# A change to a kernel

A Trainium2 kernel in raw Bass for eight cores. Each change is traced through the code before it is run; then its result is given, and at the end why.

## The inputs

The reference program's inputs, by name, type and shape, before any split over the cores:

~~~text
x: float32 [8, 56, 256]
ctx_1024: float32 [8, 1500, 128]
mask_BxS2_bf1: bool [8, 1500]
L0_xattn_Wq: float32 [256, 2048]
L0_xattn_Wk: float32 [128, 2048]
L0_xattn_Wv: float32 [128, 2048]
L0_xattn_Wo: float32 [2048, 256]
L0_xattn_gq: float32 [128]
L0_xattn_gk: float32 [128]
L0_ffn_w_fc: float32 [1024, 256]
L0_ffn_w_proj: float32 [256, 1024]
L1_xattn_Wq: float32 [256, 2048]
L1_xattn_Wk: float32 [128, 1024]
L1_xattn_Wv: float32 [128, 1024]
L1_xattn_Wo: float32 [2048, 256]
L1_ffn_gate_w: float32 [8, 256]
L1_ffn_w_gate: float32 [8, 256, 176]
L1_ffn_w_up: float32 [8, 256, 176]
L1_ffn_w_down: float32 [8, 176, 256]
L1_ffn_sw_gate: float32 [256, 352]
L1_ffn_sw_up: float32 [256, 352]
L1_ffn_sw_down: float32 [352, 256]
~~~

## The kernel

This version passes the check below. Parts that the changes do not touch are left out, as marked.

~~~python
from contextlib import ExitStack
import concourse.bass as bass
from concourse import mybir
ALU = mybir.AluOpType
ACT = mybir.ActivationFunctionType
AX = mybir.AxisListType
F32 = mybir.dt.float32
F16 = mybir.dt.float16
U8 = mybir.dt.uint8
NCORES = 8
T, DM = 56, 256
SK, CD = 1500, 128
H, HD, KV1 = 16, 128, 8
KP, KT = 125, 12
KK = DM // 128
HG = 4
NG = H // HG
QG = HG * T
PAIRS = KT // 2
LEAD = 2
# ... lines 21 to 42 left out
def build(nc, x, xtg, ctxn, ctxt, mask, wq0, wk0, wkt0, wv0, wo0, fct, pjt,
          wq1, wkt1, wvt1, wo1, gu, wd, wd_tail, out):
    with ExitStack() as st:
# ... lines 46 to 92 left out
        VO0 = HG * (HD + DM)
        wv_part = [wv_sb[:, g * HG * HD:(g + 1) * HG * HD] for g in range(NG)]
        wo_part = [vo_region[:, H * HD + g * HG * DM:H * HD + (g + 1) * HG * DM] for g in range(NG)]
        vo_hi = gu_hi_sb[:, :, :, :].rearrange("p w k n -> p (w k n)")
        wv16 = [(vo_hi[:, g * VO0:g * VO0 + HG * HD], low16(wv_part[g])) for g in range(NG)]
        wo16 = [(vo_hi[:, g * VO0 + HG * HD:(g + 1) * VO0], low16(wo_part[g])) for g in range(NG)]
# ... lines 99 to 105 left out
        ctxN = ctxN_rows[0:KP]
        ctxT16 = sb("ctxT16", [128, 2, SK], F16)
        S = sb("S", [KP, 2, KT, QG])
        sq_region = sb("sq_region", [128, 4 * HG * HD])[:, :]
        SQ_EARLY, SQ_LATE = 5, 3
        def squares(j):
            if j < LEAD * PAIRS:
                flat = S[:, :, :, :].rearrange("p b t q -> p (b t q)")
                s = SQ_EARLY - 1 - j % SQ_EARLY
            else:
                flat, s = (sq_region[0:KP], sq_region[0:KP], q_region[0:KP, 2 * H * T:])[j % SQ_LATE], (0, 1, 0)[j % SQ_LATE]
            return flat[:, s * 2 * HG * HD:(s + 1) * 2 * HG * HD].rearrange("p (t n) -> p t n", t=2)
        ktmp = sb("ktmp", [KP, KT, HG])
        ssq = sb("ssq", [KP, NG, KT, HG])
        krstd = sb("krstd", [KP, NG, KT, HG])
        macc = sb("macc", [KP, 2 * QG])
        msp = sb("msp", [KP, QG])
# ... lines 123 to 125 left out
        acT16 = sb("acT16", [128, 2, 2, QG], F16)
        oT16 = sb("oT16", [128, 2, 2, QG], F16)
# ... lines 128 to 139 left out
        mask_u8 = sb("mask_u8", [KP, KT], U8)
        mask_f = sb("mask_f", [KP, KT])
        mbias = sb("mbias", [KP, KT])
# ... lines 143 to 147 left out
        lnv = sb("lnv", [T, 1])
        lnr = sb("lnr", [T, 1])
        amx = sb("amx", [T, 2])
        wsum = sb("wsum", [128, 2])
        gam = sb("gam", [128, 2])
        thr = sb("thr", [128, 2, 2])
        zT16 = sb("zT16", [128, 2, KK, T], F16)
        hbuf = sq_region[0:T, 0:FF]
        hT16 = sb("hT16", [128, 2, FO, T], F16)
        lg, ex, rank = sb("lg", [T, E]), sb("ex", [T, E]), sb("rank", [T, E])
        comb = sb("comb", [T, E])
        rmx, rsm = sb("rmx", [T, 1]), sb("rsm", [T, 1])
        gt, eq, tri = sb("gt", [T, E, E]), sb("eq", [T, E, E]), sb("tri", [T, E, E])
        sel = ff_region[0:E, NHC * DM:NHC * DM + EH // 2].bitcast(F16)
        combT16 = sb("combT16", [E, 2, T], F16)
        sil = sq_region[:, 0:NHC * T].rearrange("p (n t) -> p n t", n=NHC)
        hid = sq_region[:, NHC * T:2 * NHC * T].rearrange("p (n t) -> p n t", n=NHC)
        hid16 = sb("hid16", [128, 2, NHC, T], F16)
        outT = sb("outT", [128, KK, T])
        banks = st.enter_context(nc.psum_tensor("banks", [128, 8, 512], F32))
        KEY_BANKS = ((0, 1, 2, 3), (0, 1))
        def key_bank(i):
            ring = KEY_BANKS[i >= LEAD * KT]
            return bank(ring[i % len(ring)]), len(ring)
        RAW_BANKS = ((2, 3), (0, 2, 3))
        PV_BANKS, MAX_BANK, O_BANK = (4, 5), 6, 7
        QUERY_BANKS = MAX_BANK, O_BANK
        QUERY_PARTS = (((0, H // 2), (H // 2, H)), ((0, HG), (HG, 2 * HG), (2 * HG, H)))
        QUERY_BANKS1, FOLD_BANKS1 = (0, 1, PV_BANKS[1]), (MAX_BANK, O_BANK, PV_BANKS[0])
        FIRST_UNITS = {(0, 0): 1, (0, 2): 2, (1, 0): 3, (1, 1): 4, (1, 2): 5}
        hT_half = [banks[:, b, 0:FO // 2 * T].rearrange("p (o t) -> p o t", t=T) for b in (2, 4)]
        HALVES = ((0, 0), (0, 1), (1, 0))
        def bank(i):
            return banks[:, i, :]
        ld_x, ld_small, ld_mask = sem("ld_x"), sem("ld_small"), sem("ld_mask")
        ld_wk = [sem(f"ld_wk{g}") for g in range(NG)]
        ld_ctxT = [sem(f"ld_ctxT{i}") for i in range(3)]
        ld_wq = [[[sem(f"ld_wq{l}_{i}_{k}") for k in range(KK)] for i in range(2)] for l in range(2)]
        ld_wkT0 = [sem(f"ld_wkT0_{i}") for i in range(2)]
        ld_wkT1, ld_ctxN = sem("ld_wkT1"), sem("ld_ctxN")
        ld_wv, ld_wo = [sem("ld_wv0"), sem("ld_wv1")], [sem("ld_wo0"), sem("ld_wo1")]
        ld_ff = [sem("ld_fc"), sem("ld_pj")]
        ld_gu, ld_wd, stored = [sem("ld_gate"), sem("ld_up")], sem("ld_wd"), sem("stored")
        idz, consts, v_chain, g_chain, low_piece = [sem(n) for n in ("idz", "consts", "v_chain", "g_chain", "low_piece")]
        ln_var, ln_rstd, xn_ready, xnT_ps, xnT_ready = [sem(n) for n in (
            "ln_var", "ln_rstd", "xn_ready", "xnT_ps", "xnT_ready")]
        x_ps = sem("x_ps")
        wkT0_high, wkT0_low = sem("wkT0_high"), sem("wkT0_low")
        wk_hi, wk_lo, ctxT_hi, ctxT_lo = sem("wk_hi"), sem("wk_lo"), sem("ctxT_hi"), sem("ctxT_lo")
        xn_hi, xn_lo, wq_hi, wq_lo_g, wq_lo_v, wkt_hi, wkt_lo, gu_hi, gu_lo, wd_hi, wd_lo = [sem(n) for n in (
            "xn_hi", "xn_lo", "wq_hi_ready", "wq_lo_g", "wq_lo_v", "wkt_hi", "wkt_lo", "gu_hi", "gu_lo", "wd_hi", "wd_lo")]
        g_ready, q_ps, q_sq, qss_ps, q_var, q_ln, q_r0, q_rstd = [sem(n) for n in (
            "g_ready", "q_ps", "q_sq", "qss_ps", "q_var", "q_ln", "q_r0", "q_rstd")]
        qT_hi, qT_lo = sem("qT_hi"), sem("qT_lo")
        qk_ps, qkf_ready, qk_hi, qk_lo = sem("qk_ps"), sem("qkf_ready"), sem("qk_hi"), sem("qk_lo")
        k_ps, k_sq, k_half, k_red, k_var, k_ln, k_r0, k_rstd = [sem(n) for n in (
            "k_ps", "k_sq", "k_half", "k_red", "k_var", "k_ln", "k_r0", "k_rstd")]
        raw, score0, score1, mstep, maccT, mcol_ready, mbc, msp_ready = [sem(n) for n in (
            "raw", "score0", "score1", "mstep", "maccT", "mcol_ready", "mbc", "msp_ready")]
        sub_v, sub_g, exp, pv, ac, acT_ps, acT_ready = [sem(n) for n in (
            "sub_v", "sub_g", "exp", "pv", "ac", "acT_ps", "acT_ready")]
        pv_first, ac_first, acT_ps_first, acT_first, oT_ps_first, oT_first = [sem(n) for n in (
            "pv_first", "ac_first", "acT_ps_first", "acT_first", "oT_ps_first", "oT_first")]
        acT_hi, acT_hi_first, oT_hi, oT_hi_first = [sem(n) for n in ("acT_hi", "acT_hi_first", "oT_hi", "oT_hi_first")]
        wo_high, vo_high, vo_low = sem("wo_high"), sem("vo_high"), sem("vo_low")
        wvo_ps, wvo_copied, wvo_lo = sem("wvo_ps"), sem("wvo_copied"), sem("wvo_lo")
        oT_ps, oT_ready, y_ps, xadd = sem("oT_ps"), sem("oT_ready"), sem("y_ps"), sem("xadd")
        mask_ready, ctx_masked = sem("mask_ready"), sem("ctx_masked")
        wabs, wsum_ps, gam_ready, thr_ready = [sem(n) for n in ("wabs", "wsum_ps", "gam_ready", "thr_ready")]
        tern_neg, tern = sem("tern_neg"), [sem("tern_fc"), sem("tern_pj")]
        z_ready, zT_ps, zT_hi, zT_lo, h_ps, h_act, h_ready, hT_ps, hT_hi, hT_lo, f_ps, f_done = [sem(n) for n in (
            "z_ready", "zT_ps", "zT_hi", "zT_lo", "h_ps", "h_act", "h_ready", "hT_ps", "hT_hi", "hT_lo",
            "f_ps", "f_done")]
        tri_ready, sel_ready, lg_ps, lg_sub, lg_exp, comb_ready, combT_ps, combT_hi, combT_lo = [
            sem(n) for n in ("tri_ready", "sel_ready", "lg_ps", "lg_sub", "lg_exp",
                             "comb_ready", "combT_ps", "combT_hi", "combT_lo")]
        gu_ps, silu, up_copied, wt_ps, hid_ready, hid_hi, hid_lo, ye_ps, out_ready = [sem(n) for n in (
            "gu_ps", "silu", "up_copied", "wt_ps", "hid_ready", "hid_hi", "hid_lo", "ye_ps", "out_ready")]
        def wait_sub(eng, u, c):
            if on_pool(u, c):
# ... lines 228 to 236 stand in the diff
        HQ = QG // 2
        WVO_BANKS = 2, 3, PV_BANKS[1], O_BANK
        X_COLUMNS = 512 - DM
        def projected(k, j=0):
            c = DM + (j * KK + k) * T
            return bank(O_BANK)[:, c:c + T]
        def projections(u):
            return u + 1 + (u + 1) // NG
# ... lines 245 to 253 stand in the diff
        MOE_PARTS = ((N0, NHC), (0, N0))
        MOE_PIECES = ((NEC, NHC), (N0, NEC), (0, N0))
        def chunk_rows(n):
            return LR if n == NHC - 1 else 128
        def by_rows(n0, n1):
            return ((n0, n1 - 1, 128), (n1 - 1, n1, LR)) if n1 == NHC else ((n0, n1, 128),)
        def part_cols(i, n0, n1):
            return slice((n0 - MOE_PARTS[i][0]) * T, (n1 - MOE_PARTS[i][0]) * T)
        UP_BANKS, GATE_BANKS, COMB_BANKS = (0, 2), (1, 3), (6, 7)
        def flat_chunks(t, n0, n1):
            return t[:, n0:n1, :].rearrange("p n t -> p (n t)")
        block = st.enter_context(nc.Block())
        @block.sync
        def _(sp):
            sp.dma_start(x_sb[:, :], x).then_inc(ld_x, 16)
            gw = HG * HD
            sp.dma_start(wk_sb[:, 0:gw], wk0[:, 0:gw]).then_inc(ld_wk[0], 16)
            for i in range(3):
                sp.dma_start(ctxT_sb[:, i * 500:(i + 1) * 500], ctxt[:, i * 500:(i + 1) * 500]).then_inc(ld_ctxT[i], 16)
            for k in range(KK):
                sp.dma_start(wq_sb[:, k, 0:QW], wq0[:, k, 0:QW]).then_inc(ld_wq[0][0][k], 16)
            sp.dma_start(small[:, 0:KK * T + KK * E + 2], xtg).then_inc(ld_small, 16)
            sp.dma_start(wk_sb[:, gw:2 * gw], wk0[:, gw:2 * gw]).then_inc(ld_wk[1], 16)
            h = H // 2
            sp.dma_start(wkT0_part[0].rearrange("p (h c) -> p h c", h=h), wkt0[:, 0:h, :]).then_inc(ld_wkT0[0], 16)
            for k in range(KK):
                sp.dma_start(wq_sb[:, k, QW:], wq0[:, k, QW:]).then_inc(ld_wq[0][1][k], 16)
            sp.dma_start(wkT0_part[1].rearrange("p (h c) -> p h c", h=h), wkt0[:, h:, :]).then_inc(ld_wkT0[1], 16)
            for g in range(2, NG):
                sp.dma_start(wk_sb[:, g * gw:(g + 1) * gw], wk0[:, g * gw:(g + 1) * gw]).then_inc(ld_wk[g], 16)
            sp.dma_start(ctxN_rows[:, :, 0:CD], ctxn).then_inc(ld_ctxN, 16)
            sp.dma_start(wv_sb, wv0).then_inc(ld_wv[0], 16)
            sp.dma_start(wo_sb.rearrange("p (h n) -> p h n", h=H), wo0).then_inc(ld_wo[0], 16)
            sp.dma_start(mask_u8[:, :], mask).then_inc(ld_mask, 16)
            sp.dma_start(fc_sb, fct).then_inc(ld_ff[0], 16)
            sp.dma_start(pj_sb, pjt).then_inc(ld_ff[1], 16)
            sp.dma_start(wkT1_sb, wkt1).then_inc(ld_wkT1, 16)
            sp.wait_ge(q_ps, 2)
            for i in range(2):
                c = slice(i * QW, (i + 1) * QW)
                for k in range(KK):
                    sp.dma_start(wq_sb[:, k, c], wq1[:, k, c]).then_inc(ld_wq[1][i][k], 16)
            sp.wait_ge(k_ps, NG * KT)
            sp.wait_ge(qk_ps, 2)
            sp.dma_start(wvT1_sb, wvt1).then_inc(ld_wv[1], 16)
            sp.dma_start(wo1_sb.rearrange("p (h n) -> p h n", h=H), wo1).then_inc(ld_wo[1], 16)
            sp.wait_ge(f_ps, 1)
            sp.dma_start(wd_sb[:, 0:NHC - 1, :], wd).then_inc(ld_wd, 16)
            sp.dma_start(wd_sb[0:LR, NHC - 1, :], wd_tail).then_inc(ld_wd, 16)
            sp.wait_ge(wvo_ps, KV1)
            for w in range(2):
                sp.dma_start(gu_sb[:, w], gu[:, w]).then_inc(ld_gu[w], 16)
            sp.wait_ge(out_ready, 1)
            sp.dma_start(out, outT[:, :, :]).then_inc(stored, 16)
            sp.wait_ge(stored, 16)
        @block.gpsimd
        def _(pool):
            pool.memset(ident[:, :], 0.0).then_inc(idz, 1)
            pool.wait_ge(idz, 1)
            pool.affine_select(out=ident[:, :], in_=ident[:, :], compare_op=ALU.not_equal, fill=1.0, base=0,
                               pattern=[[-1, 128]], channel_multiplier=1).then_inc(consts, 1)
            pool.memset(mhalf[:, :], -0.5).then_inc(consts, 1)
            pool.memset(ones[:, :], 1.0).then_inc(consts, 1)
            pool.memset(ctxN[:, :, CD:AW], 1.0).then_inc(consts, 1)
            pool.wait_ge(consts, 4)
            pieces = [0]
            def low_parts(out, whole, high):
                w = whole.shape[1]
                n = -(-w // 512)
                for j in range(n):
                    c = slice(j * w // n, (j + 1) * w // n)
                    ins = pool.tensor_tensor(out[:, c], whole[:, c], high[:, c], ALU.subtract)
                    if j < n - 1:
                        pieces[0] += 1
                        ins.then_inc(low_piece, 1)
                        pool.wait_ge(low_piece, pieces[0])
                return ins
            def ln_pow(n):
                pool.wait_ge(ln_var, n + 1)
                pool.tensor_tensor(lnr[:, :], lnv[:, :], mhalf[0:T, :], ALU.pow).then_inc(ln_rstd, 1)
# ... lines 334 to 336 left out
            def subtract(u, c):
                pool.wait_ge(msp_ready, u + 1)
                s = S[:, u % 2, c * CT:(c + 1) * CT, :]
                pool.tensor_tensor(s, s, msp[:, :].unsqueeze(1).broadcast_to([KP, CT, QG]),
# ... lines 341 to 367 left out
            for j in range(PAIRS, (LEAD + 1) * PAIRS):
# ... lines 369 to 371 left out
            for p in range(PAIRS):
                if 0 <= p - 3 < NCH - NCH // 2:
                    subtract(0, p - 3 + NCH // 2)
                key_half((LEAD + 1) * PAIRS + p)
# ... lines 376 to 388 left out
            pool.tensor_tensor(ctxN[:, :, 0:CD], ctxN[:, :, 0:CD], mask_f[:, :].unsqueeze(2).broadcast_to([KP, KT, CD]),
# ... lines 390 to 413 left out
        def _(pe):
# ... lines 415 to 417 left out
            def warm_up(n, b):
                for _ in range(n):
                    pe.matmul(bank(b)[:, 0:128], ones[:, :], ones[:, :], start=True, stop=True)
            def stream_T(n, ready):
                pe.wait_ge(xn_ready, ready)
                b = bank(MAX_BANK)
# ... lines 424 to 426 left out
            def keys(i):
# ... lines 428 to 434 left out
                for n, (lc, lw) in enumerate(HALVES):
                    mm = pe.matmul(b[0:KP, :], ctxT16[:, lc, t * KP:(t + 1) * KP],
                                   wk16[:, lw, g * HG * HD:(g + 1) * HG * HD], start=(n == 0), stop=(n == 2))
# ... lines 438 to 461 left out
            def scores(u, p):
# ... lines 463 to 469 left out
                c = slice(u % NG * QG, (u % NG + 1) * QG)
                for j in range(2):
                    t = 2 * p + j
                    for n, (lc, lq) in enumerate(HALVES):
                        mm = pe.matmul(b[0:KP, j * QG:(j + 1) * QG], ctxT16[:, lc, t * KP:(t + 1) * KP],
                                       qk16[:, lq, c], start=(n == 0), stop=(n == 2))
                mm.then_inc(raw, 1)
            def max_T(u):
# ... lines 478 to 481 left out
                for j in range(2):
                    mm = transpose(bank(MAX_BANK)[0:2 * T, j * KP:(j + 1) * KP], macc[:, j * 2 * T:(j + 1) * 2 * T])
                mm.then_inc(maccT, 1)
            def max_spread(u):
                pe.wait_ge(mcol_ready, u + 1)
                for j in range(2):
                    mm = transpose(bank(MAX_BANK)[0:KP, j * 2 * T:(j + 1) * 2 * T],
                                   mcol[:, j:j + 1].broadcast_to([2 * T, KP]))
# ... lines 490 to 516 left out
            def head_out_unit(u):
                pe.wait_ge(acT_ready, u + 1)
                wait(pe, xadd, projections(u - 1))
                head_out(u, range(HG), bank(O_BANK), oT_ps)
# ... lines 521 to 528 left out
            def project_unit(u):
                pe.wait_ge(oT_ready, u + 1)
                project(u, range(HG))
# ... lines 532 to 543 left out
            def value_project(u, heads, hi, ready, j=0):
                pe.wait_ge(wvo_lo, KV1)
                for k in range(KK):
                    for lw, la in ((0, 0), (1, 0), (0, 1)):
                        if k == lw == 0:
                            pe.wait_ge(*(hi, ready)[la])
                        for i in heads:
                            v, r = divmod(u % NG * HG + i, H // KV1)
# ... lines 552 to 555 left out
            def value_project_unit(u):
                pe.wait_ge(xadd, projections(u - 1))
                value_project(u, range(HG), (acT_hi, u + 1), (acT_ready, u + 1))
# ... lines 559 to 561 left out
            def head_out_half(u, j):
# ... lines 563 to 565 left out
                head_out(u, range(j * HG // 2, (j + 1) * HG // 2), heads_half[j], (oT_ps_first, oT_ps)[j])
            def last_project(u, j):
                pe.wait_ge(xadd, projections(u - 1) + j)
                heads = range(j * HG // 2, (j + 1) * HG // 2)
# ... lines 570 to 575 left out
            def stream_back(done, count):
                pe.wait_ge(done, count)
                for k in range(KK):
                    c = X_COLUMNS + k * 128
                    mm = transpose(bank(MAX_BANK)[0:T, c:c + 128], xT[:, k, :])
# ... lines 581 to 585 left out
            def step(u):
                l, g = divmod(u, NG)
                norms = l == 0 and g + LEAD < NG
                pieces = [(j, c) for j in range(2) for c in range(NCH)] if g > 0 else []
                late = 3 if g == 1 else 2
                for p in range(PAIRS):
                    if p == 0 and (l, g) in FIRST_UNITS:
                        pe.wait_ge(qk_lo, FIRST_UNITS[l, g])
                    if u == NG + 1 and p == 3:
                        max_spread(u - 1)
                    scores(u, p)
                    if u == NG and p in (1, 3):
                        fold_part((p + 1) // 2)
                    if g > 1 and p == 0:
                        average_T(u - 2)
                    if norms:
                        keys((g + LEAD) * KT + 2 * p)
                    if u == NG + 1 and p == 2:
                        warm_up(2, MAX_BANK)
                    if g == 1 and p == (1, 2)[l]:
                        max_T(u - 1)
                    if u == 1 and p == 2:
                        max_spread(u - 1)
                    if norms:
                        keys((g + LEAD) * KT + 2 * p + 1)
                    if u == NG - 1 and p == 5:
                        weight_means()
                    if g > 0 and p >= late:
                        attend(u - 1, *pieces.pop(0))
                    if l == 0 and g > 1 and p == 5:
                        head_out_unit(u - 2)
                    if l == 1 and g == 2 and p == 3:
                        value_project_unit(u - 2)
                for n, piece in enumerate(pieces):
                    if n == len(pieces) - 1 and g == NG - 1:
                        max_spread(u)
                    attend(u - 1, *piece)
                    if n == 2 and l == 0 and g > 1:
                        project_unit(u - 2)
                    if n == len(pieces) - 3:
                        max_T(u)
                if pieces and g < NG - 1:
                    max_spread(u)
            def drain(u):
                if u < NG:
                    value_out(0)
                else:
                    value_project_unit(u - 2)
                average_T(u - 1)
                if u < NG:
                    value_out(1)
                attend(u, 0, 0)
                if u < NG:
                    head_out_unit(u - 1)
                attend(u, 0, 1)
                if u < NG:
                    project_unit(u - 1)
                else:
                    value_project_unit(u - 1)
                attend(u, 0, 2)
                attend(u, 0, 3)
                attend(u, 1, 0)
                average_T_half(u, 0)
                attend(u, 1, 1)
                if u < NG:
                    head_out_half(u, 0)
                attend(u, 1, 2)
                last_project(u, 0)
                attend(u, 1, 3)
                warm_up(3, 1)
                average_T_half(u, 1)
                if u < NG:
                    warm_up(2, 1)
                    head_out_half(u, 1)
                warm_up(2, 1)
                last_project(u, 1)
                warm_up(1, 1)
            def query_norms(i):
                pe.wait_ge(q_sq, i + 1)
                wait(pe, k_rstd, i)
                pe.matmul(bank(PV_BANKS[i])[:, 0:QH], ones[:, :], qsq[:, i * QH:(i + 1) * QH],
                          start=True, stop=True).then_inc(qss_ps, 1)
            def fold_first(i):
                pe.wait_ge(wkT0_low, i + 1)
# ... lines 670 to 678 stand in the diff
            keys(KT)
            query_norms(0)
            keys(KT + 1)
            fold_first(0)
            for i in range(KT + 2, KT + 6):
                keys(i)
            queries(0, 1, bank(QUERY_BANKS[1]))
            for i in range(KT + 6, KT + 8):
                keys(i)
            query_norms(1)
            for i in range(KT + 8, 2 * KT):
                keys(i)
            fold_first(1)
            pe.wait_ge(k_sq, 2 * KT)
            for u in range(NG):
                step(u)
            drain(NG - 1)
            stream_back(xadd, projections(NG - 1))
            for i in range(2, 4):
                value_out(i)
            warm_up(4, 1)
            pe.wait_ge(z_ready, 1)
            for k in range(KK):
                mm = transpose(bank(MAX_BANK)[:, k * T:(k + 1) * T], xn[:, k * 128:(k + 1) * 128])
            mm.then_inc(zT_ps, 1)
            pe.wait_ge(tern[0], 2)
            for l in range(2):
                pe.wait_ge((zT_hi, zT_lo)[l], 1)
                for n in range(2):
                    for k in range(KK):
                        mm = pe.matmul(bank(n)[0:T, :], zT16[:, l, k, :], fcT16[:, k, n * 512:(n + 1) * 512],
                                       start=(l == 0 and k == 0), stop=(l == 1 and k == KK - 1))
                    if l == 1:
                        mm.then_inc(h_ps, 1)
            for i in range(4, KV1):
                value_out(i)
            pe.wait_ge(h_act, 2)
            warm_up(4, 1)
            for n in range(2):
                pe.wait_ge(h_ready, n + 1)
                if n == 0:
                    pe.wait_ge(wvo_copied, 5)
                for o in range(n * FO // 2, (n + 1) * FO // 2):
                    mm = transpose(hT_half[n][:, o % (FO // 2), :], hbuf[:, o * 128:(o + 1) * 128])
                mm.then_inc(hT_ps, 1)
            pe.wait_ge(tern[1], 2)
            for l in range(2):
                for o in range(FO):
                    if o % (FO // 2) == 0:
                        pe.wait_ge((hT_hi, hT_lo)[l], 2 * o // FO + 1)
                    for k in range(KK):
                        mm = pe.matmul(bank(k)[:, 0:T], pjT16[:, o, k * 128:(k + 1) * 128], hT16[:, l, o, :],
                                       start=(l == 0 and o == 0), stop=(l == 1 and o == FO - 1))
            mm.then_inc(f_ps, 1)
            stream_back(f_done, 1)
            warm_up(8, 1)
            def fold_part(i):
                pe.wait_ge(wkt_lo, 1)
                pe.wait_ge(qT_lo, 3 + i)
                fold(1, i, bank(FOLD_BANKS1[i]))
            stream_T(1, 2)
            warm_up(2, 2)
            for i in range(2):
                queries(1, i, bank(QUERY_BANKS1[i]))
            fold_part(0)
            queries(1, 2, bank(QUERY_BANKS1[2]))
            pe.wait_ge(ctx_masked, 1)
            for u in range(NG, 2 * NG):
                step(u)
            drain(2 * NG - 1)
            stream_back(xadd, projections(2 * NG - 1))
            warm_up(7, 1)
            stream_T(2, 3)
            warm_up(2, 1)
            pe.wait_ge(ld_small, 16)
            pe.wait_ge(xnT_ready, 1)
            for k in range(KK):
                mm = pe.matmul(bank(7)[0:T, 0:E], xnT[:, k, :], gwT[:, k, :], start=(k == 0), stop=(k == KK - 1))
            mm.then_inc(lg_ps, 1)
            def experts_in(w, i):
# ... lines 759 to 802 left out
        def _(act):
            act.preload_act_table_set("natural_log_exp_and_others")
            def wk_high(g):
                c = slice(g * HG * HD, (g + 1) * HG * HD)
# ... lines 807 to 820 left out
            def key_r0(g):
                act.wait_ge(k_var, g + 1)
                act.activation(ktmp[:, :, :], ssq[:, g, :, :], ACT.Ln).then_inc(k_ln, 1)
                act.wait_ge(k_ln, g + 1)
                act.activation(krstd[:, g, :, :], ktmp[:, :, :], ACT.Exp, scale=-0.5).then_inc(k_r0, 1)
                act.wait_ge(k_r0, 2 * g + 1)
                act.activation(key_correction(g), krstd[:, g, :, :], ACT.Square, scale=HALF_ROOT).then_inc(k_r0, 1)
            def square(i):
                act.wait_ge(k_ps, i + 1)
                j = i // 2
                wait(act, k_red, j - (SQ_EARLY if j < LEAD * PAIRS else SQ_LATE) + 1)
                act.activation(squares(j)[:, i % 2, :], key_bank(i)[0][0:KP, :], ACT.Square).then_inc(k_sq, 1)
            def copy_max(u):
# ... lines 834 to 836 left out
                act.activation(msp[:, :], bank(MAX_BANK)[0:KP, 0:QG], ACT.Copy).then_inc(msp_ready, 1)
# ... lines 838 to 862 left out
            def copy_heads(u):
                act.wait_ge(oT_ps, u + 1)
                wait(act, y_ps, projections(u - 2))
                act.activation(oT16[:, u % 2, 0, :], bank(O_BANK)[:, 0:QG], ACT.Copy).then_inc(oT_hi, 1)
            def evacuate(u, t):
# ... lines 868 to 872 left out
                src = bank(ring[n // 2 % len(ring)])[0:KP, t % 2 * QG:(t % 2 + 1) * QG]
                if t in (2, 3):
                    act.wait_ge(mstep, PAIRS * u)
                    act.activation(running_max(u)[:, (t - 2) * QG:(t - 1) * QG], src, ACT.Identity, bias=mbias[:, t:t + 1],
# ... lines 877 to 879 left out
            def copy_stream(n):
                act.wait_ge(xnT_ps, n + 1)
                b = bank(MAX_BANK)[:, 0:KK * T]
# ... lines 883 to 889 left out
            def step(u):
                l, g = divmod(u, NG)
                norms = l == 0 and g + LEAD < NG
# ... lines 893 to 911 left out
                for p in range(PAIRS):
                    for j in range(2):
                        if norms:
                            square((g + LEAD) * KT + 2 * p + j)
# ... lines 916 to 989 left out
            def query_r0(i):
# ... lines 991 to 996 left out
                act.activation(bank(PV_BANKS[i])[:, 0:QH], qrb[:, c], ACT.Square, scale=HALF_ROOT).then_inc(q_r0, 1)
# ... lines 998 to 1036 left out
            act.activation(zT16[:, 0, :, :].rearrange("p k t -> p (k t)"), bank(MAX_BANK)[:, 0:KK * T],
# ... lines 1038 to 1085 left out
        def _(dve):
# ... lines 1087 to 1092 left out
            x_back = bank(MAX_BANK)[0:T, X_COLUMNS:X_COLUMNS + DM]
            def normalise(n, src, eps, ready, factor=1.0):
# ... lines 1095 to 1099 left out
                if ready is not None:
# ... lines 1101 to 1130 left out
            def score(u, p):
                dve.wait_ge(raw, u * PAIRS + p + 1)
                if p == 0:
                    dve.wait_ge(k_rstd, u + 1)
                    if u < 2:
                        dve.wait_ge(k_red, LEAD * PAIRS - (2, 0)[u])
# ... lines 1137 to 1140 left out
                dve.tensor_tensor(S[:, u % 2, 2 * p:2 * p + 2, :].rearrange("p t (h q) -> p (t h) q", q=T),
                                  bank(ring[n % len(ring)])[0:KP, 0:2 * QG].rearrange("p (h q) -> p h q", q=T),
                                  krstd[:, u, 2 * p:2 * p + 2, :].rearrange("p t h -> p (t h)").unsqueeze(2)
                                  .broadcast_to([KP, 2 * HG, T]), ALU.mult).then_inc(score0, 1)
            def max_step(u, p):
# ... lines 1146 to 1154 left out
                if p < PAIRS - 1:
                    if u == NG - LEAD and p == 1:
# ... lines 1157 to 1160 left out
                dve.tensor_tensor(macc[:, 0:QG], r[:, 0:QG], s[:, p, 0:QG], ALU.max)
                dve.tensor_tensor(r[:, QG:], r[:, QG:], s[:, p, QG:], ALU.max).then_inc(mstep, 1)
                dve.wait_ge(mstep, PAIRS * u + p)
                dve.tensor_tensor(macc[:, 0:QG], r[:, QG:], macc[:, 0:QG], ALU.max).then_inc(mstep, 1)
            def max_column(u):
                dve.wait_ge(maccT, u + 1)
                dve.tensor_reduce(mcol[:, :], bank(MAX_BANK)[0:2 * T, 0:2 * KP].rearrange("p (j k) -> p j k", j=2),
                                  AX.X, ALU.max).then_inc(mcol_ready, 1)
            def subtract(u, c):
# ... lines 1170 to 1173 left out
                dve.tensor_tensor(s, s, bank(MAX_BANK)[0:KP, 0:QG].unsqueeze(1).broadcast_to([KP, CT, QG]),
# ... lines 1175 to 1189 left out
            def heads_low(u):
                dve.wait_ge(oT_hi, u + 1)
                dve.tensor_tensor(oT16[:, u % 2, 1, :], bank(O_BANK)[:, 0:QG], oT16[:, u % 2, 0, :],
# ... lines 1193 to 1204 left out
            def add_heads(u, j=0):
# ... lines 1206 to 1211 left out
                dve.scalar_tensor_tensor(out=stream, in0=bank(O_BANK)[:, c:c + KK * T], scalar=1.0 / (WOS if u < NG else VOS),
# ... lines 1213 to 1220 left out
            def wk_low(g):
                c = slice(g * HG * HD, (g + 1) * HG * HD)
# ... lines 1223 to 1225 left out
            def stream_low(n):
# ... lines 1227 to 1229 left out
                dve.tensor_tensor(xn16[:, 1, :, :].rearrange("p k t -> p (k t)"),
                                  bank(MAX_BANK)[:, 0:KK * T],
# ... lines 1232 to 1257 left out
            def step(u):
                l, g = divmod(u, NG)
                late = 2 - l if g == 1 else 0
                for p in range(PAIRS):
# ... lines 1262 to 1271 left out
                    if u == 0 and p < 2:
                        key_sum(LEAD * PAIRS - 2 + p)
                    if u == 0 and p == 1:
                        key_var(1)
                    if l == 0 and g + LEAD < NG and p > 0:
                        key_sum((g + LEAD) * PAIRS + p - 1)
# ... lines 1278 to 1294 left out
                    if l == 0 and g < NG - 1 and p == 4:
                        key_newton(g + LEAD - 1)
                if l == 0 and g + LEAD < NG:
                    key_sum((g + LEAD) * PAIRS + PAIRS - 1)
                    key_var(g + LEAD)
# ... lines 1300 to 1340 left out
            def query_var(i):
                dve.wait_ge(qss_ps, i + 1)
                dve.tensor_scalar(qvar[:, i * QH:(i + 1) * QH], bank(PV_BANKS[i])[:, 0:QH], 1.0 / HD, 1e-5,
                                  ALU.mult, ALU.add).then_inc(q_var, 1)
            def query_scale(i):
                c = slice(i * QH, (i + 1) * QH)
                dve.wait_ge(q_r0, 2 * i + 2)
                newton(qrb[:, c], qvar[:, c], bank(PV_BANKS[i])[:, 0:QH], q_rstd)
# ... lines 1349 to 1389 left out
            dve.tensor_tensor(zT16[:, 1, :, :].rearrange("p k t -> p (k t)"), bank(MAX_BANK)[:, 0:KK * T],
# ... lines 1391 to 1472 left out
def kernel(x, ctx_1024, mask_BxS2_bf1, L0_xattn_Wq, L0_xattn_Wk, L0_xattn_Wv, L0_xattn_Wo, L0_xattn_gq,
# ... lines 1474 to 1503 left out
    pad = np.zeros((128 - KP, KT, CD), np.float32)
    ma = arr(mask_BxS2_bf1).view(np.uint8)
    ins = []
    for b in range(NCORES):
        own = {"x": xa[b], "ctxt": ca[b].T,
               "xtg": np.concatenate([xa[b].T.reshape(KK, 128, T).transpose(1, 0, 2).reshape(128, KK * T), gate, gains], axis=1),
               "ctxn": np.concatenate([ca[b].reshape(KT, KP, CD).transpose(1, 0, 2), pad], axis=0),
               "mask": ma[b].reshape(KT, KP).T}
# ... lines 1512 to 1521 left out
~~~

## The check

Each version is built for the chip and then run in the instruction-level simulator with its race detector on. The run must end, and the outputs must be finite and agree with the reference within bounds. A version can fail by a data race, a semaphore race, a deadlock, NaN or inf, wrong values, a read of memory that it has not written, or a refusal by the build. The simulator fills memory that was never written with NaN and refuses most reads of bytes that still belong to an earlier tile.

## Change 1, to the kernel above

~~~diff
--- before.py
+++ after.py
@@ -228,9 +228,9 @@
                 eng.wait_ge(sub_g, sub_count(u, c, True))
             else:
                 eng.wait_ge(sub_v, sub_count(u, c, False))
-        MACC_BANK = KEY_BANKS[1][1]
+        MACC_BANK, MAX_BANKS0 = KEY_BANKS[1][1], (MAX_BANK, O_BANK)
         def running_max(u):
-            return bank(MACC_BANK)[0:KP, 0:2 * QG] if u >= NG - LEAD else macc[:, :]
+            return bank(MAX_BANKS0[u] if u < LEAD else MACC_BANK)[0:KP, 0:2 * QG]
         AW = CD + 1
         averages = banks[0:2 * T, PV_BANKS[0]:PV_BANKS[1] + 1, 0:AW]
         averages_T = bank(PV_BANKS[1])[:, AW:AW + QG]
@@ -245,9 +245,10 @@
         averages_T_half = [bank(b)[:, AW:AW + HQ] for b in PV_BANKS]
         heads_half = [bank(O_BANK)[:, 0:HQ], bank(0)[:, 0:HQ]]
         HALF_ROOT = 0.5 ** 0.5
-        KEY_NEWTON_BANKS = PV_BANKS[1], PV_BANKS[0], O_BANK, KEY_BANKS[1][0]
+        KEY_NEWTON_BANKS = PV_BANKS[1], PV_BANKS[0], PV_BANKS[0], KEY_BANKS[1][0]
         def key_correction(g):
-            return bank(KEY_NEWTON_BANKS[g])[0:KP, 0:KT * HG].rearrange("p (t h) -> p t h", h=HG)
+            c = 512 - KT * HG if g == 2 else 0
+            return bank(KEY_NEWTON_BANKS[g])[0:KP, c:c + KT * HG].rearrange("p (t h) -> p t h", h=HG)
         def half_sem(sems, u, j):
             return (sems[j], (u // NG + 1, u + 1)[j])
         N0 = NHC - 512 // T
@@ -670,9 +671,7 @@
                 pe.wait_ge(qT_lo, i + 1)
                 fold(0, i, bank(QUERY_BANKS[i]))
             pe.wait_ge(consts, 4)
-            warm_up(7, PV_BANKS[0])
             stream_T(0, 1)
-            warm_up(7, PV_BANKS[0])
             for i in range(KT):
                 keys(i)
             queries(0, 0, bank(QUERY_BANKS[0]))
~~~

### Trace

1. Diff by hunk.
   - `running_max(u)`: units 0 and 1 move from SBUF `macc` to PSUM bank 6 and bank 7, `[0:KP, 0:448]`. Units 2 and up keep bank 1.
   - `KEY_NEWTON_BANKS` goes from (5, 4, 7, 0) to (5, 4, 4, 0). For g == 2 the columns become 464:512 (KT*HG = 48).
   - Both `warm_up(7, PV_BANKS[0])` calls on bank 4 go.

2. Are the new operands legal? QG = 4*56 = 224, so 448 fp32 columns fit one bank of 512. The tail reads `r[:, 0:QG]` with `s[:, p, 0:QG]`, then `r[:, QG:]` with `macc`. If `s` is the S view, each instruction has one PSUM tensor. All writers are DVE with F32. Unit 2 already takes this form with bank 1. The definition of `s` is left out.

3. Is bank 6 free for unit 0? `fold_first(0)` writes bank 6. PE waits `qk_lo >= 1` by `FIRST_UNITS[(0, 0)]` before `scores(0, 0)`, and DVE's score waits for `raw`. So the fold has been copied out before a running maximum can exist. In step 0 PE only runs `scores` (banks 2, 3) and `keys` (banks 0, 1). The next bank 6 write is `max_T(0)`, at p == 1 of step 1. It reads `macc[:, 0:QG]`, whose last write follows the last read of `r` and carries `mstep`. The wait in `max_T` is left out, but the operand needs that value.

4. Is bank 7 free for unit 1? `fold_first(1)` writes it before step 0. Its low-part copy position is left out; the old correction for g = 2 was also written to bank 7 in this period. PE next writes bank 7 in `head_out_unit(0)`, step 2, p == 5, after `max_T(1)` at the end of step 1. No printed line shows a clash. Leaving bank 7 for the correction was necessary, since columns 0:48 would now overlap the maximum.

5. Do the removed warm-ups leave anything unwritten or unsignalled? They write bank 4 with start=True and increment nothing. `query_norms(0)` writes bank 4 with start=True before it is read. `stream_T(0, 1)` keeps its own wait. Only clock warmth changes.

6. Bank 4 for g = 2: who touches it? Producer: `key_r0(2)` on ACT waits `k_var >= 3`, which follows `key_var(2)` at the end of DVE step 0. Reader: DVE runs `key_newton(g + LEAD - 1)` at p == 4, so step 1 runs `key_newton(2)` and reads bank 4, partitions 0:125. Step 0's `key_newton(1)` used bank 4 columns 0:48 and precedes the `key_var(2)` that `key_r0(2)` waits for, so the two corrections do not clash.

7. What does PE do then? In step 1, `late = 3` and pieces begin (0,0), (0,1), (0,2). `averages` spans banks 4 and 5, columns 0:129, partitions 0:112. With j picking the bank, p = 3 is `attend(0, 0, 0)`, p = 4 is `attend(0, 0, 1)` and p = 5 is `attend(0, 0, 2)`, all in bank 4. The body of `attend` is left out; the averages layout is what gives the bank.

8. Is there an order? PE issues `scores(1, 4)` after `attend(0, 0, 0)`, then two key tiles, then `attend(0, 0, 1)`. If DVE's p = 4 starts with `score(1, 4)`, it waits for `raw >= 11`, which comes after the first attend and before the second. The second attend needs exp of unit 0, chunk 1. Keys wait on the square ring. Neither needs `k_rstd` of group 2, which `key_newton(2)` produces and unit 2's score consumes. The printed lines hold nothing that makes PE wait for the correction's read.

9. Do disjoint columns (464:512 against 0:129) close this? Bytes do not overlap. The Trainium skill's PSUM page, though, says that two engines on one bank × quadrant collide even at disjoint columns, and that guarding is by bank. Both accesses cover all four quadrants. The kernel follows that rule elsewhere: `head_out_unit` waits `xadd` before writing bank 7 columns 0:224, though the add reads columns from 256, and `last_project(u, 1)` waits for one add more before writing its own columns.

10. Could ACT's write collide too? The placement of `key_r0(2)` is left out. It probably precedes the first exp of unit 0, so it may be ordered by ACT's own queue. The DVE read stays the exposed one. The old bank 7 had no PE writer in step 1, so this exposure is new.

11. Weighing. No deadlock is seen, since no wait count changed. Values and written bytes look right. The running maxima in banks 6 and 7 appear closed by `qk_lo` and `mstep`. The riskiest access is the correction in bank 4 beside the unit 0 attends, with column separation only. The forecast is a PSUM bank conflict between PE and DVE in step 1. The doubt lies in left-out waits in `attend` and the DVE loop, which might order the pair.

Verdict before the run: it fails with a data race (chance of passing: 36 in 100).

### Result

The version failed with a data race.

~~~text
PsumBankConflict: PSUM bank conflict (core 0): DVE READ(banks) and the earlier PE WRITE(banks) both use PSUM bank 4, partitions 0-31, and nothing orders them: the earlier instruction is PE instruction #362 and engine DVE is only synchronized with PE instructions through #353.
Prior Instruction I-740 :  PE Matmult out=[dt.float32@banks_set+2048:[[4096, 112], [1, 129]]] in=[dt.float32@ctxN_set+645:[[1548, 125], [1, 129]], dt.float32@S_set+1120:[[5376, 125], [1, 112]]] start_tensor_calc=False stop_tensor_calc=False tile_size=(128, 128) tile_position=(0, 0) 
Current Instruction I-2959 : DVE TensorTensor wait:S[k_r0]>=6 out=[dt.float32@banks_set+2512:[[4096, 125], [1, 48]]] in=[dt.float32@banks_set+2512:[[4096, 125], [1, 48]], dt.float32@ssq_set+96:[[192, 125], [1, 48]]] op=AluOpType.mult  update:S[v_chain]++1
~~~

## Trying a fix

Steps 8 and 9 found it. PE #362 is the second attend (`S_set+1120` is 5 × 224, tile 5) in bank 4; I-2959 reads `banks_set+2512`, columns 464:512, inside `key_newton(2)` (`k_r0` >= 6). DVE is ordered only through #353. `macc[:, QG:]`, freed by the change, avoids the bank.

~~~diff
--- before.py
+++ after.py
@@ -248,6 +248,6 @@
         KEY_NEWTON_BANKS = PV_BANKS[1], PV_BANKS[0], PV_BANKS[0], KEY_BANKS[1][0]
         def key_correction(g):
-            c = 512 - KT * HG if g == 2 else 0
-            return bank(KEY_NEWTON_BANKS[g])[0:KP, c:c + KT * HG].rearrange("p (t h) -> p t h", h=HG)
+            area = macc[:, QG:2 * QG] if g == 2 else bank(KEY_NEWTON_BANKS[g])[0:KP, :]
+            return area[:, 0:KT * HG].rearrange("p (t h) -> p t h", h=HG)
         def half_sem(sems, u, j):
             return (sems[j], (u // NG + 1, u + 1)[j])
~~~

Group 2's correction now takes SBUF columns 224:272 of `macc`. The printed maxima and `max_T` touch only 0:224, so no bytes meet, and `k_r0` >= 6 still orders ACT's write before DVE's read. No allocation or count changes. The risks are a left-out use of the upper half and a later clash over the maximum in bank 7, whose next printed PE writer follows `max_T(1)`. A pass is likely. Chance of passing: 87 in 100.

The patched version passed the check.

The run confirms that the simulator finds no unordered access or wrong value with group 2's correction in `macc[:, QG:2 * QG]`; the patched version was not run on a chip. It cures the fault, since group 2's correction no longer enters PSUM. The maxima stay in banks 6 and 7 and no wait is added. "freed by the change" was read from printed lines alone. The third entry of `KEY_NEWTON_BANKS` is now unused by `key_correction`. No other printed place needs mending.

## Why change 1 failed

The deciding rule is the Trainium skill's PSUM page, as the check applies it: two engines in one bank and quadrant must be ordered, even at disjoint columns. The `k_r0` wait orders the DVE instruction after ACT's write and brings it no PE count that covers the second attend. A chip would be harmed when the two overlap: `PSUM_COLLISION` and possibly wrong data (not run).

Before the change bank 7 protected the correction: PE has no printed write there in step 1.

The trace in hindsight. Steps 6 to 9 decided it, and they hold. Step 6 calls DVE the reader; the reported instruction also writes the bank, which strengthens the finding. Steps 7, 8 and 10 rested on left-out bodies of `attend`, the DVE loop and the placement of `key_r0(2)`; the result settles that no left-out wait ordered this DVE access with the second attend. ACT's write in step 10 stays unreported. The maxima in banks 6 and 7 remain in the patched version, so the conclusions of steps 3 and 4 hold in the simulator.

To carry over. When scratch moves into free columns of a PSUM bank that another engine reads or writes, look for waits that order the two engines' accesses wherever they share a quadrant of that bank, step by step. Disjoint columns do not replace it.
